# A change to a kernel

A Trainium2 kernel in raw Bass. Each change is traced through the code before it is run; then its result is given, and at the end why.

## The inputs

The reference program's inputs, by name, type and shape:

~~~text
L0_attn_x: float32 [4, 512, 128]
L0_attn_W: float32 [32, 128]
L0_attn_b: float32 [32]
L0_ffn_U1: float32 [128, 32]
L0_ffn_V1: float32 [32, 512]
L0_ffn_b1: float32 [512]
L0_ffn_U2: float32 [512, 32]
L0_ffn_V2: float32 [32, 128]
L0_ffn_b2: float32 [128]
L0_c: float32 [4, 128]
L0_wmod: float32 [128, 768]
L1_attn_Wa: float32 [128, 128]
L1_attn_ba: float32 [128]
L1_attn_Wb: float32 [128, 128]
L1_attn_bb: float32 [128]
L1_attn_Wc: float32 [128, 128]
L1_attn_bc: float32 [128]
L1_ffn_r1_w: float32 [64, 134]
L1_ffn_r1_b: float32 [64]
L1_ffn_r2_w: float32 [32, 64]
L1_ffn_w_up: float32 [32, 512, 128]
L1_ffn_w_down: float32 [32, 128, 256]
L1_ffn_a_up: float32 [16, 256, 128]
L1_ffn_a_down: float32 [16, 128, 128]
L1_c: float32 [4, 128]
L1_wmod: float32 [128, 768]
L2_attn_Wq: float32 [128, 1024]
L2_attn_Wk: float32 [128, 1024]
L2_attn_Wv: float32 [128, 1024]
L2_attn_Wo: float32 [1024, 128]
L2_attn_bo: float32 [128]
L2_ffn_W_r: float32 [128, 128]
L2_ffn_W_k: float32 [128, 128]
L2_ffn_W_v: float32 [128, 128]
L2_ffn_mu_r: float32 [128]
L2_ffn_mu_k: float32 [128]
L2_c: float32 [4, 128]
L2_wmod: float32 [128, 768]
L3_attn_wq: float32 [1024, 128]
L3_attn_wk: float32 [256, 128]
L3_attn_wv: float32 [256, 128]
L3_attn_wo: float32 [128, 1024]
L3_attn_q_norm_w: float32 [64]
L3_attn_k_norm_w: float32 [64]
L3_ffn_wqkv: float32 [2, 128, 1536]
L3_ffn_q_scale: float32 [2, 64]
L3_ffn_k_scale: float32 [2, 64]
L3_ffn_wo: float32 [2, 512, 128]
L3_ffn_ln_g: float32 [2, 128]
L3_ffn_ln_b: float32 [2, 128]
L3_ffn_w1: float32 [2, 128, 682]
L3_ffn_b1: float32 [2, 682]
L3_ffn_w2: float32 [2, 341, 128]
L3_ffn_b2: float32 [2, 128]
L3_c: float32 [4, 128]
L3_wmod: float32 [128, 768]
~~~

## The kernel

This version passes the check below. Parts that the changes do not touch are left out, as marked.

~~~python
from contextlib import ExitStack
import numpy as np
import concourse.bass as bass
from concourse import mybir
F32 = mybir.dt.float32
U32 = mybir.dt.uint32
ALU = mybir.AluOpType
ACT = mybir.ActivationFunctionType
AX_X = mybir.AxisListType.X
C = 128
B = 4
T = 512
# ... lines 13 to 20 left out
R = 32
FB = 4
# ... lines 23 to 32 left out
HID = int(C * 4 * 2 / 3)
# ... lines 34 to 40 left out
def adaln_blocks(nc, d, out):
    ctx = ExitStack()
    with ctx:
# ... lines 44 to 47 left out
        def tmp_sb(name, shape, dt=F32):
            return scope[0].enter_context(nc.sbuf_tensor(name, shape, dt))
# ... lines 50 to 53 left out
        def sem(name):
            if name not in sems:
                sems[name] = ctx.enter_context(nc.semaphore(name))
            return sems[name]
        pair = ctx.enter_context(nc.psum_tensor("pair", [128, 2, 512], F32))
        bank = [pair[:, i, :] for i in range(2)]
# ... lines 60 to 81 left out
        lr_u1 = sb("lr_u1", [C, FB * R])
        lr_v1 = sb("lr_v1", [FB * R, 128])
        lr_u2 = sb("lr_u2", [128, FB, R])
        lr_v2 = sb("lr_v2", [FB * R, C])
# ... lines 86 to 113 left out
        def hb(b):
            return h[:, b, PAD:TP]
        def hh(b, lo, n):
            return h[:, b, PAD + lo:PAD + lo + n]
        steps = {"dve": 0, "act": 0, "pool": 0}
        def link(eng, name, ins):
            steps[name] += 1
            ins.then_inc(sem(name + "_step"), 1)
            eng.wait_ge(sem(name + "_step"), steps[name])
        LAST = 4 * 5
        block = ctx.enter_context(nc.Block())
        def x_written(k, b):
# ... lines 126 to 131 left out
            return "x_ready", 4 * (k - 1 if k <= 4 else k - 2) + b + 1
# ... lines 133 to 138 left out
        def ln_centred(pe, k, b):
            n = 4 * k + b
            src = shifted[:, b, PAD:TP] if k >= 8 else x[:, b, :]
            if k == 0:
                pe.wait_ge(sem(f"rows_loaded{b}"), 16)
            else:
                name, count = x_written(k, b)
                pe.wait_ge(sem(name), count)
            if n >= 3:
                pe.wait_ge(sem("ln_normed"), n if 24 <= n < 28 else n - 1 if n >= 30 else n - 2)
            pe.matmul(ln_bank(n), centre[:, :], src, start=True, stop=True).then_inc(sem("ln_centred"), 1)
        def ln_variance(pe, k, b):
            n = 4 * k + b
            pe.wait_ge(sem("ln_squared"), n + 1)
            if n:
                pe.wait_ge(sem("ln_log"), n)
            pe.matmul(bank[1 if n >= 28 else 3][:, :], mean[:, :], ln_square[:, n % 2, :], start=True, stop=True) \
              .then_inc(sem("ln_variance"), 1)
        def ln_pe(pe, k, before=None, behind_two=None, behind=None):
            def centred(b):
                if before:
                    before(b)
                ln_centred(pe, k, b)
            centred(0)
            for b in range(B):
                if b == 2 and behind_two:
                    behind_two()
                if b + 1 < B:
                    centred(b + 1)
                ln_variance(pe, k, b)
                if behind:
                    behind(b)
        def ln_squared(act, k, b):
            n = 4 * k + b
            act.wait_ge(sem("ln_centred"), n + 1)
            if n >= 2:
                act.wait_ge(sem("ln_variance"), n - 1)
            nc.scalar.activation(ln_square[:, n % 2, :], ln_bank(n), ACT.Square).then_inc(sem("ln_squared"), 1)
        def ln_root(act, k, b):
            n = 4 * k + b
            act.wait_ge(sem("ln_variance"), n + 1)
# ... lines 180 to 184 left out
            if n >= 2:
                act.wait_ge(sem("ln_normed"), n - 1)
# ... lines 187 to 197 left out
        def ln_normed(dve, k, b):
            n = 4 * k + b
            dve.wait_ge(sem("ln_rstd"), n + 1)
            if n >= 2:
                dve.wait_ge(sem("h_ready"), n - 1)
            nc.vector.tensor_tensor(ln_norm[:, n % 2, :], ln_bank(n), ln_rstd[:, n % 2, :],
                                    ALU.mult).then_inc(sem("ln_normed"), 1)
        def ln_dve(dve, k, ahead=None):
            for b in range(B):
                if ahead:
                    ahead(b)
                ln_normed(dve, k, b)
        def ln_scaled(pool, k, b):
# ... lines 211 to 213 left out
            pool.wait_ge(sem("ln_normed"), n + 1)
            dst = conv_h[:, T * b:T * b + T] if k == 0 else mlp_in[b] if k >= 8 else hb(b)
            scale, bias = (scale1(k, b), shift(k, b)) if k < 8 else (v("ln_g", k - 8), v("ln_b", k - 8))
            nc.gpsimd.tensor_scalar(dst, ln_norm[:, n % 2, :], scale, bias, ALU.mult, ALU.add) \
              .then_inc(sem("h_ready"), 1)
# ... lines 219 to 231 left out
        def mod_dve(dve, bank_at, lo, hi):
            raw = bank_at[:, 0:24 * (hi - lo)].rearrange("p (l i j b) -> p l i j b", i=2, j=3, b=B)
            into = mod[:, lo:hi, :, :].rearrange("p l (i j) b -> p l i j b", j=3)
            above, below = gate_above[:, lo:hi, :, :], gate_below[:, lo:hi, :, :]
            for l in range(hi - lo):
# ... lines 237 to 239 left out
            for l in range(hi - lo):
# ... lines 241 to 243 left out
            link(dve, "dve", last)
            for l in range(hi - lo):
# ... lines 246 to 248 left out
            link(dve, "dve", last)
            for l in range(hi - lo):
                last = nc.vector.tensor_tensor(into[:, l, :, 2, :], above[:, l, :, :], below[:, l, :, :], ALU.add)
            link(dve, "dve", last)
# ... lines 253 to 268 left out
        def conv_pe(pe):
            mod_pe(pe, bank[7], range(1, 3), first=1)
            pe.wait_ge(sem("h_ready"), 4)
            for r in range(K):
                half = 64 * (r % 2)
                last = pe.matmul(bank[4][half:half + 64, K * (r // 2):K * (r // 2) + K],
                                 conv_h[:, r:N:K], conv_w[:, K - r:2 * K - r], start=True, stop=True)
            last.then_inc(sem("conv_logits"), 1)
            pe.wait_ge(sem("ln_normed"), 4)
            for b in range(B):
                htok_pe(pe, bank[b], lambda i: conv_h[:, T * b + 128 * i:T * b + 128 * i + 128])
            for g in range(4):
                pe.wait_ge(sem("conv_prob"), g + 1)
                for i in range(4):
                    last = pe.transpose(bank[4 + g][:, 128 * i:128 * i + 128],
                                        prob4[:, 4 * g + i, :, :].rearrange("p a b -> p (a b)"), ident[:, :])
                last.then_inc(sem("conv_probT"), 1)
            pe.wait_ge(sem("htok_ready"), 1)
            mod_pe(pe, bank[0], range(3, 4), first=3)
            pe.wait_ge(sem("conv_band"), 8)
            def taken(b):
                pe.wait_ge(sem("htok_ready"), b + 1)
                pe.wait_ge(sem("pv_zeroed"), b + 1)
                for i in range(TB):
                    t, back = TB * b + i, K if i else 0
                    last = pe.matmul(bank[4 + b][:, 128 * i - back:128 * i + 128], htok[:, t, :],
                                     band[:, t, K - back:], start=False, stop=(i == TB - 1), skip_group_check=True)
                last.then_inc(sem("pv_raw"), 1)
            taken(0)
            taken(1)
            ln_centred(pe, 1, 0)
            taken(2)
            ln_centred(pe, 1, 1)
            taken(3)
            ln_variance(pe, 1, 0)
            ln_centred(pe, 1, 2)
# ... lines 305 to 310 stand in the diff
            nc.scalar.activation(htok[:, TB * b:TB * b + TB, :],
                                 source[:, :].rearrange("p (i c) -> p i c", i=TB), ACT.Copy) \
              .then_inc(sem("htok_ready"), 1)
        def conv_act(act):
            act.wait_ge(sem("conv_shifted"), 1)
            nc.scalar.activation(logit[:, :, :], logit[:, :, :], ACT.Exp).then_inc(sem("conv_exp"), 1)
            for b in range(B):
                htok_act(act, b, 0, bank[b])
            act.wait_ge(sem("filled"), 2)
            for b in range(B):
                act.wait_ge(sem("conv_band"), 2 * b + 2)
                nc.scalar.activation(bank[4 + b][:, :], zeros[:, :], ACT.Copy).then_inc(sem("pv_zeroed"), 1)
        def conv_dve(dve):
            dve.wait_ge(sem("conv_logits"), 1)
            dve.wait_ge(sem("conv_tables"), 64)
            link(dve, "dve", nc.vector.tensor_tensor(
                logit[:, :, :], bank[4][:, :].rearrange("p (r j) -> p r j", j=K), conv_bias[:, :, :], ALU.add))
            link(dve, "dve", nc.vector.tensor_reduce(row_max[:, :], logit[:, :, :], AX_X, ALU.max))
            nc.vector.tensor_tensor(logit[:, :, :], logit[:, :, :],
                                    row_max[:, :].unsqueeze(2).to_broadcast([128, 16, K]), ALU.subtract) \
              .then_inc(sem("conv_shifted"), 1)
            dve.wait_ge(sem("conv_exp"), 1)
            link(dve, "dve", nc.vector.tensor_reduce(row_sum[:, :], logit[:, :, :], AX_X, ALU.add))
            link(dve, "dve", nc.vector.reciprocal(row_inv[:, :], row_sum[:, :]))
            for g in range(4):
                rows = slice(4 * g, 4 * g + 4)
                nc.vector.tensor_tensor(prob4[:, rows, :, :], logit[:, rows, :].unsqueeze(2).to_broadcast([128, 4, 4, K]),
                                        row_inv[:, rows].unsqueeze(2).unsqueeze(3).to_broadcast([128, 4, 4, K]),
                                        ALU.mult).then_inc(sem("conv_prob"), 1)
            dve.wait_ge(sem("filled"), 3)
            for g in range(4):
                dve.wait_ge(sem("conv_probT"), g + 1)
                p = bank[4 + g][:, :].rearrange("s (r t q) -> s t q r", r=8, q=TB)
                m = conv_mask[:, :, 8 * g:8 * g + 8].unsqueeze(1).to_broadcast([128, TILES, TB, 8])
                nc.vector.tensor_tensor(band[:, :, K:].rearrange("s t (q r) -> s t q r", r=K)[:, :, :, 8 * g:8 * g + 8],
                                        p, m, ALU.mult).then_inc(sem("conv_band"), 1)
                m = conv_edge[:, 8 * g:8 * g + 8].unsqueeze(1).to_broadcast([K, TILES - 1, 8])
                nc.vector.tensor_tensor(band[0:K, 1:, 8 * g:8 * g + 8], p[0:K, 0:TILES - 1, TB - 1, :], m, ALU.mult) \
                  .then_inc(sem("conv_band"), 1)
            dve.wait_ge(sem("mod_raw"), 3)
            mod_dve(dve, bank[0], 3, 4)
            for b in range(B):
                dve.wait_ge(sem("pv_raw"), b + 1)
                nc.vector.scalar_tensor_tensor(x[:, b, :], bank[4 + b][:, :], gate(0, b), x[:, b, :],
                                               ALU.mult, ALU.add).then_inc(sem("x_ready"), 1)
        next_block()
        lr_p = tmp_sb("lr_p", [128, B, T])
        lr_h = tmp_sb("lr_h", [128, 2, FB, T])
# ... lines 359 to 377 stand in the diff
                if b:
                    pe.wait_ge(sem("lr_q_ready"), b)
                for f in range(FB):
                    last = pe.matmul(bank[3][32 * f:32 * f + 32, :], lr_u2[:, f, :], lr_h[:, b % 2, f, :],
                                     start=True, stop=True)
# ... lines 383 to 417 stand in the diff
                    dve.wait_ge(sem("lr_out"), b - 1)
                nc.vector.tensor_copy(lr_q[:, b % 2, :], bank[3][:, :]).then_inc(sem("lr_q_ready"), 1)
            def add(b):
                dve.wait_ge(sem("lr_out"), b + 1)
# ... lines 422 to 432 stand in the diff
            for b in range(B):
                q(b)
                if b:
                    add(b - 1)
            add(B - 1)
        next_block()
# ... lines 439 to 451 stand in the diff
                    pe.matmul(scan_banks(b)[i][:, :], scan_w[:, i, :], hb(b), start=True, stop=True) \
                      .then_inc(sem("scan_raw"), 1)
        def scan_act(act):
            for b in range(B):
                if b >= 2:
                    act.wait_ge(sem("x_ready"), 8 + b - 1)
                for i, (dst, f, bias) in enumerate(((scan_a, ACT.Sigmoid, "scan_ba"), (scan_b, ACT.Tanh, "scan_bb"),
                                                    (scan_c, ACT.Sigmoid, "scan_bc"))):
# ... lines 460 to 483 stand in the diff
        bn = tmp_sb("bn", [128, TILES, 6])
        mv = tmp_sb("mv", [128, TILES, 2])
        stat = tmp_sb("stat", [128, TILES, 6])
        near_zero = tmp_sb("near_zero", [C, B, T])
        statT = tmp_sb("statT", [5, B, T])
        r_hid = tmp_sb("r_hid", [64, B, T])
        prob = tmp_sb("prob", [128, TILES, E])
        r_max = tmp_sb("r_max", [128, TILES])
        r_sum = tmp_sb("r_sum", [128, TILES])
        r_inv = tmp_sb("r_inv", [128, TILES])
        top8 = tmp_sb("top8", [128, TILES, 8])
        top8_at = tmp_sb("top8_at", [128, TILES, 8], U32)
        pick = tmp_sb("pick", [128, 2, TILES])
        onehot = tmp_sb("onehot", [128, 2, TILES, E])
        hit = tmp_sb("hit", [128, TILES, E])
        score = tmp_sb("score", [128, 4, B, E])
        scoreT = tmp_sb("scoreT", [128, T])
        rest = [tmp_sb(f"rest{i}", [128, T]) for i in range(2)]
        best = tmp_sb("best", [128, CAP])
        LIST = 128
        cand = tmp_sb("cand", [E, B, LIST])
        merged = [tmp_sb(f"merged{i}", [E, 2, LIST]) for i in range(2)]
        best_all = tmp_sb("best_all", [E, CAP])
        cutT = tmp_sb("cutT", [2, B, E])
        above_last = tmp_sb("above_last", [E, CAP])
        cut = tmp_sb("cut", [E, 2])
        cut4 = tmp_sb("cut4", [128, 2])
        ones = tmp_sb("ones", [128, T])
        is_gt = tmp_sb("is_gt", [128, T])
        is_eq = tmp_sb("is_eq", [128, T])
        cum_gt = tmp_sb("cum_gt", [128, T])
        cum_eq = tmp_sb("cum_eq", [128, T])
        totals = tmp_sb("totals", [128, 2])
        offset = tmp_sb("offset", [128, 2])
        looked = tmp_sb("looked", [128, 2, TILES, E])
# ... lines 519 to 535 left out
        def up(u, q, j):
            return bank[2 * u + q][:, 0:4 * CAP].rearrange("p (j c) -> p j c", c=CAP)[:, j:j + 2, :]
# ... lines 538 to 547 left out
        def moe_tokens_pe(pe, b):
            pe.wait_ge(sem("h_ready"), 12 + b + 1)
            htok_pe(pe, bank[4 + b], lambda i: hh(b, 128 * i, 128))
        def moe_hidden_pe(pe, b):
            if b == 2:
                pe.wait_ge(sem("ln_log"), 16)
            else:
                pe.wait_ge(sem("ln_normed"), {0: 14, 1: 15, 3: 16}[b])
            pe.matmul(bank[HID_BANK[b]][0:64, :], r1_c[:, :], hb(b), start=True, stop=False)
        def norm3_pe(pe):
            ln_centred(pe, 3, 0)
            ln_centred(pe, 3, 1)
            ln_variance(pe, 3, 0)
            ln_centred(pe, 3, 2)
            ln_variance(pe, 3, 1)
            ln_centred(pe, 3, 3)
            ln_variance(pe, 3, 2)
# ... lines 565 to 567 left out
            ln_variance(pe, 3, 3)
# ... lines 569 to 667 left out
        def moe_magnitude_act(act, b):
            act.wait_ge(sem("h_ready"), 12 + b + 1)
            nc.scalar.activation(near_zero[:, b, :], hb(b), ACT.Abs).then_inc(sem("moe_magnitude"), 1)
# ... lines 671 to 685 left out
        def moe_act_engine(act):
# ... lines 687 to 702 left out
            for g in range(G):
# ... lines 704 to 706 left out
                for q in range(3):
                    act.wait_ge(sem("moe_up"), 3 * g + q + 1)
                    src = up(u, q, 0) if q < 2 else bank[4 + u][:, 0:2 * CAP].rearrange("p (j c) -> p j c", j=2)
# ... lines 710 to 719 left out
        def moe_stats_dve(dve, b):
# ... lines 721 to 726 left out
            link(dve, "dve", last)
        def moe_dve(dve):
            def L(ins):
                link(dve, "dve", ins)
# ... lines 731 to 743 left out
            nc.vector.tensor_tensor(prob[:, :, :], logits, r_max[:, :].unsqueeze(2).to_broadcast([128, TILES, E]),
                                    ALU.subtract).then_inc(sem("moe_shifted"), 1)
# ... lines 746 to 847 left out
            for g in range(G):
                u = g % 2
                for q in range(2):
                    dve.wait_ge(sem("moe_silued"), 3 * g + q + 1)
                    nc.vector.tensor_tensor(moe_act[u][:, q, :].rearrange("p (j c) -> p j c", j=2),
                                            moe_silu[u][:, q, :].rearrange("p (j c) -> p j c", j=2),
                                            up(u, q, 2), ALU.mult).then_inc(sem("moe_acted"), 1)
# ... lines 855 to 861 left out
        def moe_sums_dve(dve, b):
# ... lines 863 to 866 left out
            link(dve, "dve", last)
# ... lines 868 to 871 left out
        def moe_add_dve(dve, b):
            dve.wait_ge(sem("moe_out"), b + 1)
            nc.vector.scalar_tensor_tensor(x[:, b, :], bank[4 + b][:, :], gate(3, b), x[:, b, :],
                                           ALU.mult, ALU.add).then_inc(sem("x_ready"), 1)
# ... lines 876 to 943 left out
        CHUNK_AT = {c: 128 * (4 * f + i) for f, fill in enumerate(FILLS) for i, c in enumerate(fill)}
# ... lines 945 to 963 left out
        def att_project(pe, u, piece):
            b, p = divmod(u, PAIRS)
            if piece == 0 and p == 0:
                pe.wait_ge(sem("h_ready"), 16 + b + 1)
            if u or piece:
                pe.wait_ge(sem("proj_read"), 3 * u + piece)
            if piece < 2:
                last = pe.matmul(bank[0][:, :], att_w[:, p, piece, :], hb(b), start=True, stop=True)
# ... lines 972 to 976 left out
        def att_scores(pe, u, s):
            if s == 0:
                pe.wait_ge(sem("roped"), 4 * u + 4)
                if u == 0:
                    pe.wait_ge(sem("ln_normed"), 20)
# ... lines 982 to 984 left out
            for t, at in STEPS[s]:
                for hd in range(2):
                    lo = 64 * hd
                    last = pe.matmul(score_bank(u, s, hd)[:, at:at + keys(t)],
                                     q_rope[u % 2][lo:lo + 64, 128 * t:128 * t + 128],
                                     k_rope[u % 2][lo:lo + 64, 0:keys(t)], start=True, stop=True)
# ... lines 991 to 1002 left out
        def att_values(pe, u, chunks):
# ... lines 1004 to 1007 left out
            for jc in chunks:
                pe.wait_ge(sem("pt_ready"), 5 * u + (2, 4, 5, 4)[jc])
                for hd in range(2):
                    lo, at = 64 * hd, CHUNK_AT[hd, jc, jc]
                    last = pe.matmul(bank[7][lo:lo + 64, 128 * jc:T], v_tok[u % 3][:, jc, lo:lo + 64],
# ... lines 1013 to 1019 left out
        def norm4_pe(pe):
            moe_out_pe(pe, 0)
            moe_out_pe(pe, 1)
            ln_centred(pe, 4, 0)
            ln_variance(pe, 4, 0)
            moe_out_pe(pe, 2)
            ln_centred(pe, 4, 1)
            ln_variance(pe, 4, 1)
# ... lines 1028 to 1030 left out
            ln_centred(pe, 4, 2)
            ln_variance(pe, 4, 2)
            ln_centred(pe, 4, 3)
            att_project(pe, 0, 1)
            ln_variance(pe, 4, 3)
        def att_pe(pe):
            for u in range(-2, UNITS + 1):
# ... lines 1038 to 1047 left out
                if u == UNITS - 1:
                    pe.wait_ge(sem("s_exp"), 8 * UNITS)
                    ln_variance(pe, 5, 0)
                if u == UNITS:
                    ln_centred(pe, 5, 2)
                if out:
                    att_output(pe, u - 1)
                if u == UNITS - 1:
                    ln_centred(pe, 5, 1)
# ... lines 1057 to 1070 left out
                if u == UNITS - 2:
                    pe.wait_ge(sem("proj_read"), 3 * UNITS)
                    ln_centred(pe, 5, 0)
                if u == UNITS - 1:
                    ln_variance(pe, 5, 1)
            ln_variance(pe, 5, 2)
# ... lines 1077 to 1156 left out
        def norm4_dve(dve):
# ... lines 1158 to 1161 left out
            ln_normed(dve, 4, 0)
            moe_add_dve(dve, B - 1)
            ln_normed(dve, 4, 1)
            dve.wait_ge(sem("att_tables"), 32)
            att_rope(dve, 0, 0)
            ln_normed(dve, 4, 2)
            att_rope(dve, 0, 1)
            ln_normed(dve, 4, 3)
        def att_dve(dve):
# ... lines 1171 to 1187 left out
            def add(u):
                b = u // PAIRS
                if u % PAIRS == 0:
                    dve.wait_ge(sem("h_ready"), 16 + b + 1)
# ... lines 1192 to 1197 left out
            link(dve, "dve", nc.vector.tensor_scalar(gate_bo[:, :], mod[:, 2, 2, :], v("attn2_bo"), None, ALU.mult))
            for u in range(-2, UNITS + 1):
# ... lines 1200 to 1202 left out
                if u == UNITS:
                    ln_normed(dve, 5, 0)
# ... lines 1205 to 1226 left out
            ln_normed(dve, 5, 1)
            mix_inputs(dve, 0)
            ln_normed(dve, 5, 2)
# ... lines 1230 to 1260 left out
        def mix_products(pe, b):
            pe.wait_ge(sem("mix_in"), 2 * b + 2)
            if b:
                pe.wait_ge(sem("x_ready"), 16 + b)
# ... lines 1265 to 1272 left out
        def mix_gates(act, b):
            e, below = mix_gate[:, b % 2, :], mix_below[b % 2]
            act.wait_ge(sem("mix_kr"), 2 * b + 1)
            if b >= 2:
                act.wait_ge(sem("x_ready"), 16 + b - 1)
# ... lines 1278 to 1297 left out
        def mix_add(dve, b):
            e, below = mix_gate[:, b % 2, :], mix_below[b % 2]
            dve.wait_ge(sem("mix_gated"), 4 * b + 3)
            link(dve, "dve", nc.vector.scalar_tensor_tensor(e, bank[5][:, :], 0.0, e, ALU.is_ge, ALU.max))
            dve.wait_ge(sem("mix_gated"), 4 * b + 4)
            link(dve, "dve", nc.vector.tensor_tensor(e, e, below, ALU.mult))
            dve.wait_ge(sem("mix_v"), b + 1)
            link(dve, "dve", nc.vector.tensor_tensor(e, bank[4][:, :], e, ALU.mult))
            nc.vector.scalar_tensor_tensor(x[:, b, :], e, gate(5, b), x[:, b, :], ALU.mult, ALU.add) \
              .then_inc(sem("x_ready"), 1)
        def mix_moves(pool, b):
            pool.wait_ge(sem("h_ready"), 20 + b + 1)
            if b >= 2:
                pool.wait_ge(sem("mix_in"), 2 * b - 2)
            nc.gpsimd.tensor_tensor(mix_move[:, b % 2, :], hb(b), hh(b, -1, T), ALU.subtract) \
# ... lines 1313 to 1347 left out
        def win_scores(pe, W, a, u, key_parts, mask=None):
            if u:
                pe.wait_ge(sem("win_exp"), W.at("win_exp", u))
            if mask is not None:
                for half in range(2):
                    for hd in range(2):
                        lo, to = 64 * hd, 64 * side(hd, half)
                        pe.matmul(bank[2 + half][to:to + 64, :], ident_bf[lo:lo + 64, lo:lo + 64],
                                  mask[lo:lo + 64, 512 * half:512 * half + 512], start=True, stop=True)
            for k in range(4):
                for n in range(len(key_parts(k))):
                    for half in range(2):
                        j = 4 * half + k
                        at, keys = key_parts(j)[n]
                        for hd in range(2):
                            lo, to = 64 * hd, 64 * side(hd, half)
                            src = keys(lo)
                            last = pe.matmul(bank[2 + half][to:to + 64, 128 * k + at:128 * k + at + src.shape[-1]],
                                             a["q"][u % 2][lo:lo + 64, 64 * j:64 * j + 64], src,
                                             start=mask is None, stop=True, skip_group_check=mask is not None)
            last.then_inc(sem("win_s"), 1)
        def win_query_sums(pe, sq):
            for k in range(4):
                for half in range(2):
                    for hd in range(2):
                        lo, to, j = 64 * hd, 64 * side(hd, half), 4 * half + k
                        last = pe.matmul(bank[half][to:to + 64, k:k + 1], sq[lo:lo + 64, 64 * j:64 * j + 64],
                                         head_sum[lo:lo + 64, lo:lo + 1], start=True, stop=True)
# ... lines 1376 to 1384 left out
        def win_values(pe, W, a, u, values_of):
            if u:
                pe.wait_ge(sem("win_pv_read"), W.at("win_pv_read", u))
            for half in range(2):
                pe.wait_ge(sem("win_pt_read"), W.at("win_pt_read", u, half + 1))
                for j in range(4 * half, 4 * half + 4):
                    for hd in range(2):
                        lo, at = 64 * hd, 128 * j + 64 * side(hd, half)
                        last = pe.matmul(bank[4][lo:lo + 64, 64 * j:64 * j + 64], values_of(u, j)[:, lo:lo + 64],
# ... lines 1394 to 1456 left out
        def kv_key(pe, j):
            b = j // 2
            if j % 2 == 0:
                pe.wait_ge(sem("h_ready"), 24 + b + 1)
            if j >= 2:
                pe.wait_ge(sem("kv_key"), j - 1)
            pe.matmul(bank[(2, 6)[j % 2]][:, :], kv_w[:, 0, 128 * (j % 2):128 * (j % 2) + 128], hb(b),
# ... lines 1464 to 1502 left out
        def mid_pe(pe):
            pe.wait_ge(sem("early_loaded"), 96)
            pe.wait_ge(sem("pt_ready"), 5 * UNITS)
            for s in range(B + 2):
# ... lines 1507 to 1509 left out
                if s == 0:
                    ln_centred(pe, 5, 3)
                if norm:
                    ln_centred(pe, 6, s - 1)
# ... lines 1514 to 1520 left out
                if s == 0:
                    ln_variance(pe, 5, 3)
# ... lines 1523 to 1526 left out
                if norm:
                    if s >= 2:
                        pe.wait_ge(sem("kv_logged"), j + 1)
                    ln_variance(pe, 6, s - 1)
# ... lines 1531 to 1556 left out
        def mid_dve(dve):
            link(dve, "dve", nc.vector.tensor_scalar(q_w8[:, :], v("qn_w"), 0.125, None, ALU.mult))
            for i in range(2):
                link(dve, "dve", nc.vector.memset(kv_k[i][:, :, 0:PAD], 0.0))
            for s in range(B + 2):
# ... lines 1562 to 1565 left out
                if s == 0:
                    ln_normed(dve, 5, 3)
                if s >= 2:
                    kv_scale(dve, 2 * (s - 2))
                if 1 <= s <= B:
                    ln_normed(dve, 6, s - 1)
# ... lines 1572 to 1587 left out
        def alibi_pe(pe):
            pe.wait_ge(sem("ln_normed"), 28)
            pe.wait_ge(sem("x_ready"), 20)
            W, a = W6, A6
            def key_parts(u):
                b, p = divmod(u, PAIRS)
                return lambda j: [(0, lambda lo: kv_k[p % 2][lo:lo + 64, b, 64 * j + 128 - SHORT:64 * j + 128])]
            def project(u):
                if u:
                    pe.wait_ge(sem("win_q"), W.at("win_q", u))
                pe.matmul(bank[5][:, :], alibi_wq[:, u % PAIRS, :], hb(u // PAIRS), start=True, stop=True) \
# ... lines 1599 to 1617 left out
            for s in slots(W):
# ... lines 1619 to 1624 left out
                if left == 2:
                    pe.wait_ge(sem("win_log"), W.after()["win_log"])
                    ln_variance(pe, 7, 0)
                on(W, output, s - 1)
                if left == 2:
                    pe.wait_ge(sem("win_q"), W.after()["win_q"])
                    ln_centred(pe, 7, 1)
                if left == 1:
                    ln_variance(pe, 7, 1)
                on(W, values, s)
                if left == 3:
                    pe.wait_ge(sem("win_log"), W.after()["win_log"])
                    ln_centred(pe, 7, 0)
                if left == 1:
                    ln_centred(pe, 7, 2)
            ln_variance(pe, 7, 2)
            ln_centred(pe, 7, 3)
            ln_variance(pe, 7, 3)
# ... lines 1643 to 1692 left out
        def alibi_dve(dve):
            W, a = W6, A6
            def shift_h(b):
                dve.wait_ge(sem("h_ready"), 28 + b + 1)
# ... lines 1697 to 1724 left out
            for s in slots(W):
                left = W.units - s
                on(W, heads, s - 1)
                if left < 2:
                    ln_normed(dve, 7, 1 - left)
# ... lines 1730 to 1738 left out
            for b in range(B):
                if b >= 2:
                    ln_normed(dve, 7, b)
# ... lines 1742 to 1748 left out
        def alibi_sp(sp):
            sp.wait_ge(sem("h_ready"), 17)
# ... lines 1751 to 1782 left out
        def scale_tables(dve, l):
            for j, name in enumerate(("q_scale", "q_scale_rot", "k_scale", "k_scale_rot")):
                link(dve, "dve", nc.vector.tensor_scalar(scaled_tab[:, j, :], qk_tab[:, j, :], v(name, l), None, ALU.mult))
        def local_pe(pe, l):
            W, a = layers[l], A7
            def tokens(b, lo, n):
                return shifted[:, b, PAD + lo:PAD + lo + n]
            def key_parts(u):
                k = win_k[u % 2]
                def parts(j):
                    if j % 2:
                        return [(0, lambda lo: k[lo:lo + 64, 64 * j:64 * j + 128])]
                    return [(0, lambda lo: k[lo:lo + 64, PAD + 64 * j:PAD + 64 * j + 64]),
                            (64, lambda lo: k[lo:lo + 64, 64 * j:64 * j + 64])]
                return parts
            def project(u, piece):
# ... lines 1799 to 1806 left out
                elif piece == 0:
                    pe.wait_ge(sem("ln_normed"), 31)
# ... lines 1809 to 1812 left out
                elif piece == 1:
                    pe.wait_ge(sem("ln_normed"), 32 + 4 * l)
# ... lines 1815 to 1856 left out
            for s in slots(W):
# ... lines 1858 to 1865 left out
                if left == 2:
                    pe.wait_ge(sem("win_log"), W.after()["win_log"])
                    ln_variance(pe, k, 0)
                on(W, output, s - 1)
                if left == 2:
                    pe.wait_ge(sem("win_v_read"), W.after()["win_v_read"])
                    ln_centred(pe, k, 1)
                if left == 1:
                    ln_variance(pe, k, 1)
                on(W, project, s + 2, 2)
                on(W, values, s)
                if left == 3:
                    ln_centred(pe, k, 0)
                if left == 1:
                    ln_centred(pe, k, 2)
            ln_variance(pe, k, 2)
# ... lines 1882 to 1948 left out
        def local_dve(dve, l):
# ... lines 1950 to 1974 left out
            def add(u):
                if W.last(u):
                    dve.wait_ge(sem("win_out"), W.at("win_out", u, 1))
                    row = hb(u // LP)
# ... lines 1979 to 1983 left out
            for s in slots(W):
# ... lines 1985 to 1990 left out
                if left < 2:
                    ln_normed(dve, k, 1 - left)
# ... lines 1993 to 2002 left out
            ln_normed(dve, k, 2)
            ln_normed(dve, k, 3)
# ... lines 2005 to 2067 left out
        def mlp_pe(pe, l):
            def up(f):
                b, c = divmod(f, 3)
                n = min(128, HID - 128 * c)
                if c == 0:
                    pe.wait_ge(sem("h_ready"), 4 * (8 + l) + b + 1)
                if f >= 2:
                    pe.wait_ge(sem("mlp_hidden"), 12 * l + f - 1)
                for half in range(2):
                    lo = HID * half + 128 * c
                    last = pe.matmul(up_bank(f, half)[0:n, :], w1[:, l, lo:lo + n], mlp_in[b], start=True, stop=True)
                last.then_inc(sem("up_raw"), 1)
            def down(f):
# ... lines 2081 to 2083 left out
                if c == 0 and b == 0:
                    pe.wait_ge(sem("ln_normed"), 4 * (8 + l) + 3)
# ... lines 2086 to 2090 left out
            up(0)
            ln_centred(pe, 8 + l, 3)
            up(1)
            ln_variance(pe, 8 + l, 3)
            down(0)
            for f in range(1, 3 * B):
                if f + 1 < 3 * B:
                    up(f + 1)
                down(f)
        def mlp_act(act, l):
            for f in range(12 * l, 12 * l + 12):
                c = f % 3
                n = min(128, HID - 128 * c)
                act.wait_ge(sem("up_raw"), FB * B + f + 1)
                if f >= 2:
                    act.wait_ge(sem("mlp_hidden"), f - 1)
                nc.scalar.activation(mlp_gelu[f % 2][0:n, :], up_bank(f, 1)[0:n, :], ACT.Gelu,
                                     bias=v("b1g", 3 * l + c)[0:n, :]).then_inc(sem("up_acted"), 1)
        def mlp_dve(dve, l, then):
            def update(b):
                dve.wait_ge(sem("mlp_hid_read"), 12 * l + 3 * b + 3)
                nc.vector.scalar_tensor_tensor(hb(b), down_bank(b)[:, :], v("b2", l), hb(b), ALU.add, ALU.add) \
# ... lines 2113 to 2115 left out
            for b in range(B):
                for c in range(3):
                    f = 12 * l + 3 * b + c
                    n = min(128, HID - 128 * c)
                    dve.wait_ge(sem("up_acted"), FB * B + f + 1)
# ... lines 2121 to 2128 left out
        def final_dve(dve, b):
            nc.vector.scalar_tensor_tensor(x[:, b, :], hb(b), gate(7, b), x[:, b, :], ALU.mult, ALU.add) \
              .then_inc(sem("x_ready"), 1)
        @block.sync
        def _(sp):
# ... lines 2134 to 2144 left out
            for p in range(2):
                sp.dma_start(conv_bias[64 * p:64 * p + 64, :, :],
                             d["conv_bias"][p:p + 1, :, :].to_broadcast([64, 16, K])).then_inc(sem("conv_tables"), 16)
            sp.dma_start(conv_mask[:, :, :], d["conv_mask"]).then_inc(sem("conv_tables"), 16)
            sp.dma_start(conv_edge[:, :], d["conv_edge"]).then_inc(sem("conv_tables"), 16)
            sp.dma_start(vec[:, :], d["vec"]).then_inc(sem("consts"), 16)
            sp.dma_start(head_sum[:, :], d["head_sum"]).then_inc(sem("kv_loaded"), 16)
            sp.dma_start(lr_u1[:, :], d["lr_u1"]).then_inc(sem("early_loaded"), 16)
            sp.dma_start(lr_v1[:, :], d["lr_v1"]).then_inc(sem("early_loaded"), 16)
            sp.dma_start(lr_u2[:, :, :], d["lr_u2"]).then_inc(sem("early_loaded"), 16)
            sp.dma_start(lr_v2[:, :], d["lr_v2"]).then_inc(sem("early_loaded"), 16)
            sp.dma_start(scan_w[:, :, :], d["scan_w"]).then_inc(sem("early_loaded"), 16)
            sp.dma_start(mix_w[:, :, :], d["mix_w"]).then_inc(sem("early_loaded"), 16)
            sp.dma_start(att_w[:, :, :, :], d["att_w"]).then_inc(sem("att_w_loaded"), 16)
            sp.dma_start(att_wo[:, :, :], d["att_wo"]).then_inc(sem("att_w_loaded"), 16)
            sp.dma_start(rope_tab[:, :, :], d["rope_tab"]).then_inc(sem("att_tables"), 16)
            sp.dma_start(att_mask[:, :], d["att_mask"]).then_inc(sem("att_tables"), 16)
            moe_sp(sp)
            alibi_sp(sp)
            prefetch_sp(sp)
            sloped_sp(sp)
            local_sp(sp)
            for b in range(B):
                sp.wait_ge(sem("x_ready"), LAST + b + 1)
                sp.dma_start(out[:, b, :], x[:, b, :]).then_inc(sem("stored"), 16)
            sp.wait_ge(sem("stored"), 16 * B)
        @block.gpsimd
        def _(pool):
            nc.gpsimd.memset(rms_eps[:, :], 0.01)
            nc.gpsimd.memset(tiny[:, :], 1e-29)
            nc.gpsimd.memset(one_col[:, :], 1.0)
            nc.gpsimd.memset(ln_clip[:, :], 15.0 * LN2)
            nc.gpsimd.memset(eps_col[:, :], EPS).then_inc(sem("filled"), 1)
            nc.gpsimd.memset(zeros[:, :], 0.0).then_inc(sem("filled"), 1)
            nc.gpsimd.memset(h[:, :, 0:PAD], 0.0)
            nc.gpsimd.memset(band[:, :, 0:K], 0.0).then_inc(sem("filled"), 1)
# ... lines 2181 to 2187 stand in the diff
            moe_pool(pool)
            att_pool(pool)
            mid_pool(pool)
            alibi_pool(pool)
            ln_pool(pool, 7)
            clear_pool(pool)
            for l in range(2):
                local_pool(pool, l)
                ln_pool(pool, 8 + l)
        @block.scalar
        def _(act):
            mod_act(act)
            ln_act(act, 0)
            conv_act(act)
            act.wait_ge(sem("consts"), 64)
            ln_act(act, 1)
            lr_act(act)
            ln_act(act, 2)
            scan_act(act)
            norm3_act(act)
            moe_act_engine(act)
            norm4_act(act)
            att_act(act)
            mid_act(act)
            alibi_act(act)
            for l in range(2):
                local_act(act, l)
                mlp_act(act, l)
        @block.vector
        def _(dve):
            def mod_first(b):
                if b == 1:
                    dve.wait_ge(sem("mod_raw"), 1)
                    mod_dve(dve, bank[6], 0, 1)
            ln_dve(dve, 0, ahead=mod_first)
            dve.wait_ge(sem("mod_raw"), 2)
# ... lines 2224 to 2230 stand in the diff
            ln_normed(dve, 3, 0)
            ln_normed(dve, 3, 1)
            moe_bins_dve(dve, 0)
            ln_normed(dve, 3, 2)
            moe_stats_dve(dve, 0)
            ln_normed(dve, 3, 3)
            for b in range(1, B):
                moe_bins_dve(dve, b)
                moe_stats_dve(dve, b)
            moe_dve(dve)
            norm4_dve(dve)
            att_dve(dve)
            mid_dve(dve)
            dve.wait_ge(sem("kv_loaded"), 64)
            dve.wait_ge(sem("local_loaded"), 64)
            nc.vector.tensor_copy(ident_bf[:, :], ident[:, :]).then_inc(sem("mask_ready"), 1)
            nc.vector.tensor_copy(mask_bf[:, :], mask_in).then_inc(sem("mask_ready"), 1)
            scale_tables(dve, 0)
            alibi_dve(dve)
            for l in range(2):
                local_dve(dve, l)
                if l == 0:
                    scale_tables(dve, 1)
                mlp_dve(dve, l, (lambda b: final_dve(dve, b)) if l else (lambda b: shift_dve(dve, b)))
        @block.tensor
        def _(pe):
            pe.wait_ge(sem("ln_loaded"), 32)
            def mod_first():
                pe.wait_ge(sem("cond_ready"), 1)
                pe.wait_ge(sem("wmod_loaded"), 16)
                mod_pe(pe, bank[6], range(1))
            ln_pe(pe, 0, behind_two=mod_first)
# ... lines 2263 to 2271 stand in the diff
            att_pe(pe)
            mid_pe(pe)
            alibi_pe(pe)
            pe.wait_ge(sem("local_loaded"), 64)
            for l in range(2):
                local_pe(pe, l)
                mlp_pe(pe, l)
def _layouts(a):
    f = np.float32
    d = {"x": a["L0_attn_x"].transpose(2, 0, 1)}
    d["cond"] = np.concatenate([a[f"L{i}_c"] for i in range(4)], 0).T
    d["wmod"] = np.stack([a[f"L{i}_wmod"] for i in range(4)], 1)
    d["ident"] = np.eye(128, dtype=f)
    d["centre"] = (np.eye(C) - 1.0 / C).astype(f)
    d["mean"] = np.full((C, C), 1.0 / C, f)
    vec = np.zeros((128, NVEC), f)
    def put(name, *cols):
        for i, col in enumerate(cols):
            vec[:len(col), VEC[name][0] + i] = col
    put("ffn0_b1", *a["L0_ffn_b1"].reshape(4, 128))
    put("ffn0_b2", a["L0_ffn_b2"])
    for n in ("ba", "bb", "bc"):
        put("scan_" + n, a["L1_attn_" + n])
    put("r1_b", a["L1_ffn_r1_b"])
    put("attn2_bo", a["L2_attn_bo"])
    put("mu_r", a["L2_ffn_mu_r"])
    put("mu_k", a["L2_ffn_mu_k"])
    put("qn_w", np.tile(a["L3_attn_q_norm_w"], 2))
    put("kn_w", np.tile(a["L3_attn_k_norm_w"], 2))
    couples = np.arange(64).reshape(2, 32).T.reshape(-1)
    for l in range(2):
        for n in ("q_scale", "k_scale"):
            s = a["L3_ffn_" + n][l]
            vec[:, VEC[n][0] + l] = np.tile(s[couples], 2)
            vec[:, VEC[n + "_rot"][0] + l] = np.tile(s[couples[np.arange(64) ^ 1]], 2)
    put("ln_g", *a["L3_ffn_ln_g"])
# ... lines 2308 to 2322 left out
    d["lr_u1"] = np.tile(a["L0_ffn_U1"], (1, 4))
    d["lr_v1"] = a["L0_ffn_V1"].reshape(32, 4, 128).transpose(1, 0, 2).reshape(128, 128)
# ... lines 2325 to 2334 left out
    up = a["L1_ffn_w_up"].transpose(0, 2, 1).reshape(16, 2, C, 512).transpose(0, 2, 1, 3).reshape(16, C, 1024)
    down = a["L1_ffn_w_down"].transpose(0, 2, 1).reshape(16, 2, 2, 128, C).transpose(0, 3, 1, 2, 4).reshape(16, 128, 512)
    d["moe_w"] = np.concatenate([up, down, a["L1_ffn_a_up"].transpose(0, 2, 1), a["L1_ffn_a_down"].transpose(0, 2, 1)], 2)
# ... lines 2338 to 2395 left out
~~~

## The check

Each version is built for the chip and then run in the instruction-level simulator with its race detector on. The run must end, and the outputs must be finite and agree with the reference within bounds. A version can fail by a data race, a semaphore race, a deadlock, NaN or inf, wrong values, a read of memory that it has not written, or a refusal by the build. The simulator fills memory that was never written with NaN and refuses most reads of bytes that still belong to an earlier tile.

## Change 1, to the kernel above

~~~diff
--- before.py
+++ after.py
@@ -305,6 +305,8 @@
             ln_variance(pe, 1, 1)
             ln_centred(pe, 1, 3)
             ln_variance(pe, 1, 2)
+            pe.wait_ge(sem("early_loaded"), 96)
+            lr_rank(pe, 0)
             ln_variance(pe, 1, 3)
         def htok_act(act, b, base, source):
             act.wait_ge(sem("htok_raw"), base + b + 1)
@@ -359,19 +361,22 @@
         lr_q = tmp_sb("lr_q", [128, 2, T])
         gate_b2 = tmp_sb("gate_b2", [128, B])
         RANK_BANK = [4, 2, 0, 1]
-        OUT_BANK = [2, 0, 4, 5]
+        OUT_BANK = [2, 2, 1, 4]
+        UP_RING = [4, 5, 6, 7, 0, 1]
+        def lr_bank(b, f):
+            return bank[UP_RING[(FB * b + f) % len(UP_RING)]]
+        def lr_rank(pe, b):
+            pe.wait_ge(sem("h_ready"), 4 + b + 1)
+            pe.matmul(bank[RANK_BANK[b]][:, :], lr_u1[:, :], hb(b), start=True, stop=True) \
+              .then_inc(sem("lr_p_raw"), 1)
         def lr_pe(pe):
-            def rank(b):
-                pe.wait_ge(sem("h_ready"), 4 + b + 1)
-                pe.matmul(bank[RANK_BANK[b]][:, :], lr_u1[:, :], hb(b), start=True, stop=True) \
-                  .then_inc(sem("lr_p_raw"), 1)
             def up(b):
                 pe.wait_ge(sem("lr_p_ready"), b + 1)
                 if b:
-                    pe.wait_ge(sem("up_acted"), FB * b)
+                    pe.wait_ge(sem("up_acted"), FB * b - 2)
                 for f in range(FB):
                     lo = 32 * f
-                    pe.matmul(bank[4 + f][:, :], lr_v1[lo:lo + 32, :], lr_p[lo:lo + 32, b, :],
+                    pe.matmul(lr_bank(b, f)[:, :], lr_v1[lo:lo + 32, :], lr_p[lo:lo + 32, b, :],
                               start=True, stop=True).then_inc(sem("up_raw"), 1)
             def down(b):
                 pe.wait_ge(sem("up_acted"), FB * b + FB)
@@ -383,35 +388,52 @@
                 last.then_inc(sem("lr_q_raw"), 1)
             def output(b):
                 pe.wait_ge(sem("lr_q_ready"), b + 1)
+                if b == 1:
+                    pe.wait_ge(sem("x_ready"), 4 + 1)
                 pe.matmul(bank[OUT_BANK[b]][:, :], lr_v2[:, :], lr_q[:, b % 2, :], start=True, stop=True) \
                   .then_inc(sem("lr_out"), 1)
-            pe.wait_ge(sem("early_loaded"), 96)
-            pe.wait_ge(sem("x_ready"), 4)
-            for b in range(B):
-                rank(b)
-                if b == 1:
-                    up(0)
+            lr_rank(pe, 1)
+            up(0)
+            lr_rank(pe, 2)
+            lr_rank(pe, 3)
             pe.wait_ge(sem("lr_p_ready"), B)
-            pe.wait_ge(sem("ln_normed"), 8)
             for b in range(B):
                 if b + 1 < B:
                     up(b + 1)
+                else:
+                    ln_centred(pe, 2, 0)
                 down(b)
                 if b:
                     output(b - 1)
             output(B - 1)
+        def norm2_pe(pe):
+            pe.wait_ge(sem("up_acted"), 3 * FB)
+            ln_centred(pe, 2, 1)
+            pe.wait_ge(sem("lr_q_ready"), B)
+            ln_variance(pe, 2, 0)
+            ln_centred(pe, 2, 2)
+            ln_variance(pe, 2, 1)
+            ln_centred(pe, 2, 3)
+            ln_variance(pe, 2, 2)
+            ln_variance(pe, 2, 3)
         def lr_act(act):
             for b in range(B):
                 if b >= 2:
                     act.wait_ge(sem("lr_q_raw"), b - 1)
                 for f in range(FB):
                     act.wait_ge(sem("up_raw"), FB * b + f + 1)
-                    nc.scalar.activation(lr_h[:, b % 2, f, :], bank[4 + f][:, :], ACT.Gelu_apprx_tanh,
+                    nc.scalar.activation(lr_h[:, b % 2, f, :], lr_bank(b, f)[:, :], ACT.Gelu_apprx_tanh,
                                          bias=v("ffn0_b1", f)).then_inc(sem("up_acted"), 1)
+        def lr_p_dve(dve, b):
+            dve.wait_ge(sem("lr_p_raw"), b + 1)
+            nc.vector.tensor_copy(lr_p[:, b, :], bank[RANK_BANK[b]][:, :]).then_inc(sem("lr_p_ready"), 1)
+        def norm1_dve(dve):
+            ln_normed(dve, 1, 0)
+            ln_normed(dve, 1, 1)
+            lr_p_dve(dve, 0)
+            ln_normed(dve, 1, 2)
+            ln_normed(dve, 1, 3)
         def lr_dve(dve):
-            def p(b):
-                dve.wait_ge(sem("lr_p_raw"), b + 1)
-                nc.vector.tensor_copy(lr_p[:, b, :], bank[RANK_BANK[b]][:, :]).then_inc(sem("lr_p_ready"), 1)
             def q(b):
                 dve.wait_ge(sem("lr_q_raw"), b + 1)
                 if b >= 2:
@@ -422,11 +444,10 @@
                 dve.wait_ge(sem("lr_biased"), b + 1)
                 nc.vector.scalar_tensor_tensor(x[:, b, :], bank[OUT_BANK[b]][:, :], gate(1, b), x[:, b, :],
                                                ALU.mult, ALU.add).then_inc(sem("x_ready"), 1)
-            p(0)
-            p(1)
+            lr_p_dve(dve, 1)
             link(dve, "dve", nc.vector.tensor_scalar(gate_b2[:, :], mod[:, 0, 5, :], v("ffn0_b2"), None, ALU.mult))
-            p(2)
-            p(3)
+            lr_p_dve(dve, 2)
+            lr_p_dve(dve, 3)
             for b in range(B):
                 nc.vector.tensor_scalar(x[:, b, :], x[:, b, :], gate_b2[:, b:b + 1], None, ALU.add) \
                   .then_inc(sem("lr_biased"), 1)
@@ -439,13 +460,14 @@
         scan_a = tmp_sb("scan_a", [C, 2, T])
         scan_b = tmp_sb("scan_b", [C, 2, T])
         scan_c = tmp_sb("scan_c", [C, 2, T])
-        scan_1a = tmp_sb("scan_1a", [C, 2, T])
+        scan_s = tmp_sb("scan_s", [C, 2, T])
         def scan_banks(b):
-            return (bank[7], bank[0], bank[1]) if b % 2 == 0 else (bank[4], bank[5], bank[6])
+            return tuple(bank[i] for i in ((4, 5, 6), (7, 0, 1), (4, 5, 6), (7, 2, 3))[b])
         def scan_pe(pe):
-            pe.wait_ge(sem("ln_normed"), 12)
             for b in range(B):
                 pe.wait_ge(sem("h_ready"), 8 + b + 1)
+                if b == 1:
+                    pe.wait_ge(sem("ln_normed"), 12)
                 if b >= 2:
                     pe.wait_ge(sem("scan_gates"), 3 * (b - 1))
                 for i in range(3):
@@ -460,24 +482,16 @@
                     act.wait_ge(sem("scan_raw"), 3 * b + i + 1)
                     nc.scalar.activation(dst[:, b % 2, :], scan_banks(b)[i][:, :], f, bias=v(bias)) \
                       .then_inc(sem("scan_gates"), 1)
-        def scan_pool(pool):
-            for b in range(B):
-                pool.wait_ge(sem("scan_gates"), 3 * b + 1)
-                if b >= 2:
-                    pool.wait_ge(sem("scan_in"), b - 1)
-                nc.gpsimd.tensor_scalar(scan_1a[:, b % 2, :], scan_a[:, b % 2, :], -1.0, 1.0,
-                                        ALU.mult, ALU.add).then_inc(sem("scan_1a_ready"), 1)
         def scan_dve(dve):
             for b in range(B):
                 i = b % 2
+                dve.wait_ge(sem("scan_gates"), 3 * b + 2)
+                link(dve, "dve", nc.vector.scalar_tensor_tensor(scan_b[:, i, :], scan_a[:, i, :], 1.0, scan_b[:, i, :],
+                                                                ALU.subtract, ALU.mult))
+                link(dve, "dve", nc.vector.tensor_tensor_scan(scan_s[:, i, :], scan_a[:, i, :], scan_b[:, i, :],
+                                                              0.0, ALU.mult, ALU.subtract))
                 dve.wait_ge(sem("scan_gates"), 3 * b + 3)
-                dve.wait_ge(sem("scan_1a_ready"), b + 1)
-                nc.vector.tensor_tensor(scan_b[:, i, :], scan_1a[:, i, :], scan_b[:, i, :], ALU.mult) \
-                  .then_inc(sem("scan_in"), 1)
-                dve.wait_ge(sem("scan_in"), b + 1)
-                link(dve, "dve", nc.vector.tensor_tensor_scan(scan_1a[:, i, :], scan_a[:, i, :], scan_b[:, i, :],
-                                                              0.0, ALU.mult, ALU.add))
-                link(dve, "dve", nc.vector.tensor_tensor(scan_c[:, i, :], scan_c[:, i, :], scan_1a[:, i, :], ALU.mult))
+                link(dve, "dve", nc.vector.tensor_tensor(scan_c[:, i, :], scan_c[:, i, :], scan_s[:, i, :], ALU.mult))
                 nc.vector.scalar_tensor_tensor(x[:, b, :], scan_c[:, i, :], gate(2, b), x[:, b, :],
                                                ALU.mult, ALU.add).then_inc(sem("x_ready"), 1)
         next_block()
@@ -2181,7 +2195,6 @@
             ln_pool(pool, 0)
             ln_pool(pool, 1)
             ln_pool(pool, 2)
-            scan_pool(pool)
             moe_spread_pool(pool)
             ln_pool(pool, 3)
             moe_near_pool(pool)
@@ -2224,7 +2237,7 @@
             mod_dve(dve, bank[7], 1, 3)
             conv_dve(dve)
             dve.wait_ge(sem("consts"), 64)
-            ln_dve(dve, 1)
+            norm1_dve(dve)
             lr_dve(dve)
             ln_dve(dve, 2)
             scan_dve(dve)
@@ -2263,9 +2276,9 @@
             pe.wait_ge(sem("consts"), 64)
             conv_pe(pe)
             lr_pe(pe)
-            ln_pe(pe, 2)
+            norm2_pe(pe)
             scan_pe(pe)
-            pe.wait_ge(sem("scan_gates"), 9)
+            pe.wait_ge(sem("scan_gates"), 6)
             norm3_pe(pe)
             moe_pe(pe)
             norm4_pe(pe)
~~~

### Trace

1. Diff, in order.
 - conv_pe: waits `early_loaded` 96 and issues `lr_rank(pe, 0)` before `ln_variance(pe, 1, 3)`.
 - Bank tables: `OUT_BANK` becomes [2, 2, 1, 4]. `UP_RING` has six banks. `lr_rank` is hoisted out of `lr_pe`.
 - `up`: waits `up_acted` at FB*b - 2 and writes ring banks. `output(1)` waits `x_ready` 5.
 - `lr_pe`: drops the waits on `x_ready` 4 and `ln_normed` 8. `ln_centred(pe, 2, 0)` now runs inside the last loop trip.
 - New `norm2_pe`. `lr_act` reads the ring. `lr_p_dve` and `norm1_dve` are new, and `lr_dve` calls `lr_p_dve`.
 - Scan: new bank tuples, `ln_normed` 12 only at b = 1, `scan_pool` removed, `scan_s` replaces `scan_1a`, and the DVE arithmetic changes. The wait before norm3 drops from `scan_gates` 9 to 6.

2. `lr_rank(pe, 0)` in conv_pe writes bank 4. Its last reader is the x update of b = 0 (`x_ready` 1), and `ln_centred(pe, 1, 0)` already waited for that. Its operand `lr_u1` is covered by `early_loaded` 96: six DMAs of 16 each are printed. The rank needs `h_ready` 5, hence `ln_normed` 5.
 Can the DVE block it? `norm1_dve` does normed 5 and 6, then waits `lr_p_raw` 1. Ahead of the rank, PE needs `ln_normed` 5 (n = 7), `ln_squared` 7 and `ln_log` 6. None of these needs the seventh normed. No cycle appears.

3. `lr_p` is scratch, written earlier than before. The PE reads of conv scratch in `taken` are issued before the rank, and matmuls complete in program order. `lr_p_raw` 1 therefore covers them. The ACT and DVE conv work precedes on the chain through `pv_raw` and `x_ready`.

4. Which banks does `ln_bank` use for n = 4..11? Its definition is left out, but the passing code constrains it. The wait `n - 2` gives a ring of three. In conv_pe, n = 4, 5, 6 run while banks 4 to 7 serve pv and bank 3 is the variance bank, so the ring is likely {0, 1, 2}.
 Old ranks 1, 2, 3 write banks 2, 0, 1; rank 1 does so after `h_ready` 6 only, that is, after normed 6. n = 7 was already issued by then. So bank 2 holds n = 5, and likely bank 0 holds n = 6 and bank 1 holds n = 7. Continuing the ring, n = 8 is bank 2, n = 9 bank 0, n = 10 bank 1 and n = 11 bank 2. The old `OUT_BANK` [2, 0, 4, 5] fits: n = 8 waits `x_ready` 5 and n = 9 waits `x_ready` 6.

5. The up ring.
 - up(0): banks 4, 5, 6, 7. Bank 4 is freed by `lr_p_ready` 1. The others are freed by `x_ready` 4, waited in `ln_centred(pe, 1, 3)`.
 - up(1): flat 4..7, banks 0, 1, 4, 5. Ranks 2 and 3 are freed by `lr_p_ready` 4, and banks 4 and 5 by `up_acted` 2.
 - up(2): flat 8..11, banks 6, 7, 0, 1, needing `up_acted` 6. The wait is 8 - 2 = 6.
 - up(3): flat 12..15, banks 4..7, needing and waiting 10.
 The ring holds. The dropped `ln_normed` 8 is implied by `h_ready` 8 in `lr_rank(pe, 3)`.

6. The outputs in bank 2.
 - Trip b = 1: output(0) writes bank 2, whose rank 1 data was read by `lr_p_ready` 2.
 - Trip b = 2: output(1) waits `lr_q_ready` 2 and `x_ready` 5, so add(0) has read bank 2. It then writes bank 2 and raises `lr_out` to 2. The DVE order q(0), q(1), add(0), q(2), add(1) lets `x_ready` 5 arrive, so there is no deadlock.
 - Trip b = 3: `up(4)` does not exist, so `ln_centred(pe, 2, 0)` is the very next PE work.

7. Does anything hold `ln_centred(pe, 2, 0)` until add(1) has read bank 2? Its waits are `x_written(2, 0)` and `ln_normed`. By `return "x_ready", 4 * (k - 1 if k <= 4 else k - 2) + b + 1` the first is `x_ready` 5, and the second is 8 - 2 = 6. Both are already met.
 add(1) reads `bank[OUT_BANK[1]]`, which is bank 2. It is gated by `lr_out` 2, which the immediately preceding matmul raises, and it signals `x_ready` 6. No PE wait between output(1) and the n = 8 centring asks for 6.
 So the centring matmul, with `start=True`, overwrites output(1)'s full [128, 512] result while DVE reads it or before it does. Under the Trainium skill's PSUM page, a TensorE write and a VectorE read of one bank and quadrant at the same time also raise a collision.

8. Could an omitted line rescue this? Lines 126 to 131 of `x_written` could special-case a k, but for k = 2, b = 0 the printed formula already served the old schedule. A different bank for n = 8 would break the ring that its wait `n - 2` and the old rank and out banks describe. The suspicion stands.

9. The rest of norm2. n = 9 uses bank 0, last flat 10, freed by `up_acted` 12. Variance in bank 3 waits `lr_q_ready` 4. n = 10 uses bank 1 with out(2), read at `x_ready` 7, exactly its wait. n = 11 uses bank 2 after `x_ready` 8. Only n = 8 lacks its count.

10. Scan. b = 0 uses banks 4, 5, 6: out(3) was read at `x_ready` 8, waited by n = 11. b = 1 uses 7, 0, 1 after `ln_normed` 12. b = 2 waits `scan_gates` 3. b = 3 waits 6 and uses 7, 2, 3. norm3's n = 12 and 13 in banks 0 and 1 need `scan_gates` 6, which is waited. Its first variance, in bank 3, waits `ln_squared` 13, issued on ACT's strict FIFO after all twelve gates, and n = 14 in bank 2 follows it on PE.

11. Scan arithmetic: scan_b becomes (a - 1)*b. The recurrence a*s - (a - 1)*b equals a*s + (1 - a)*b, the old value. `link` covers each same-engine dependency, and all operands are SBUF. Removing `scan_pool` drops pool waits on gates 1, 4, 7, 10 and `scan_in`. What `moe_spread_pool` writes and waits on is left out, so it is not judged.

12. Weighing: the arithmetic, up ring and scan waits close. The unordered bank 2 pair, PE's n = 8 centring against DVE's add(1), exists on every schedule and is met first, before any wrong x could reach the output. The forecast is a data race in PSUM reported by the detector.

Verdict before the run: it fails with a data race (chance of passing: 6 in 100).

### Result

The version failed with a data race.

~~~text
PsumBankConflict: PSUM bank conflict (core 0): DVE READ(bank2) and the earlier PE WRITE(bank2) both use PSUM bank 2, partitions 0-31, and nothing orders them: the earlier instruction is PE instruction #155 and engine DVE is only synchronized with PE instructions through #154.
Prior Instruction I-9714 :  PE Matmult wait:S[ln_normed]>=6 out=[dt.float32@bank2_set:[[512, 128], [1, 512]]] in=[dt.float32@x_set:[[2048, 128], [1, 512]], dt.float32@centre_set:[[128, 128], [1, 128]]] start_tensor_calc=True stop_tensor_calc=True tile_size=(128, 128) tile_position=(0, 0)  update:S[ln_centred]++1
Current Instruction I-5614 : DVE TensorScalarPtr wait:S[lr_biased]>=2 out=[dt.float32@x_set+512:[[2048, 128], [1, 512]]] in=[dt.float32@bank2_set:[[512, 128], [1, 512]], dt.float32@mod_set+21:[[96, 128], [1, 1]], dt.float32@x_set+512:[[2048, 128], [1, 512]]] op0=AluOpType.mult reverse0=False op1=AluOpType.add reverse1=False apply_transpose=False is_tensor_scalar_addr=False is_scalar_tensor_tensor=True is_tensor_tensor_scan=False negate_second_output=False  update:S[x_ready]++1
~~~

## Trying a fix

Step 7 of the trace found this fault. PE #155, waiting `ln_normed` 6, is the n = 8 centring into bank 2; #154 is `output(1)`; the DVE read at `x_set+512`, behind `lr_biased` 2, is `add(1)`. The centring needs `x_ready` 6, so that count belongs directly before its call.

~~~diff
--- before.py
+++ after.py
@@ -402,4 +402,5 @@
                     up(b + 1)
                 else:
+                    pe.wait_ge(sem("x_ready"), 4 + 2)
                     ln_centred(pe, 2, 0)
                 down(b)
~~~

`x_ready` 6 comes from `add(1)`, so bank 2 is read before the centring overwrites it. No cycle arises: `add(1)` follows `q(2)`, and both need only `down(2)` and `output(1)`, issued one trip earlier. The batches 2 and 3 leave through banks 1 and 4 and meet their counts. The remaining risk is a hidden fault in the scan, or in left-out pool code that relied on `scan_pool`. Chance of passing: 87 in 100.

The patched version passed the check.

The run confirms that waiting for `x_ready` 6 removes the conflict and ends without deadlock; the patched version was not run on a chip. The patch cures the fault: the centring has to follow `add(1)` in any case, because both use bank 2. `down(3)`, which comes after the centring on PE, is held behind that wait too. The forecast's "both need only `down(2)` and `output(1)`" is false: `add(1)` also waits `lr_biased` 2, and `q(2)` waits `lr_out` 1, from `output(0)`. Neither makes a cycle, since DVE raises `lr_biased` before `q(0)`, and PE issues `output(0)` before `output(1)`.

## Why change 1 failed

The rule comes from the code's waits and the Trainium skill's PSUM page: a TensorE write must be ordered against a VectorE read of one bank and quadrant. Before the change, `output(1)` used bank 0 and bank 2 held `output(0)`, whose reader the centring's `x_ready` 5 covered. A chip would be harmed (not run): an early matmul overwrites `output(1)`'s result, and an overlapping one raises `PSUM_COLLISION`.

The trace in hindsight. The forecast was right, and step 7 decided it. Step 4 inferred the three-bank ring with `ln_bank` left out, and step 8 rested on the printed return of `x_written` with the lines before it left out. The message settles the bank of n = 8 and its `ln_normed` wait. The patched version leaves the up ring, the scan banks and the removal of `scan_pool` as they were, so those passed the check too, including the `moe_spread_pool` part that step 11 left unjudged.

To carry over. When a PSUM result is moved to another bank, or a later matmul into its bank is hoisted, check that some wait orders that matmul after the last reader of the result now there: a wait that was enough for the old tenant can be one count short.
